# Attention softmax start-up: the first two low-half probability passes moved later on VectorE, with a second exponential buffer and a two-column reciprocal scale

A Trainium2 kernel in raw Bass, reviewed for correctness before it was run.

## The reference

~~~python
import numpy as np
import jax
import jax.numpy as jnp
def _softmax(x, axis=-1):
    return jax.nn.softmax(x, axis=axis)
def _gelu(x):
    return jax.nn.gelu(x, approximate=True)
def _silu(x):
    return jax.nn.silu(x)
def _sigmoid(x):
    return jax.nn.sigmoid(x)
def _layernorm(x, axis=-1, eps=1e-05):
    m = jnp.mean(x, axis=axis, keepdims=True)
    v = jnp.var(x, axis=axis, keepdims=True)
    return (x - m) / jnp.sqrt(v + eps)
def _scatter_add(tgt, idx, src, axis=0):
    return tgt.at[idx].add(src)
def _segment_sum(src, seg, n):
    return jax.ops.segment_sum(src, seg, n)
kernel_name = 'mk_seq_preln_d1_jaxref_r4_d938a2'
def setup_inputs(seed: int=0):
    np.random.seed(seed)
    _w = jnp.asarray
    def _L0_attn_setup():
        import jax, jax.numpy as jnp
        import numpy as np
        H = 1024
        D = H // 4
        key = jax.random.key(seed)
        k1, k2, k3, k4, k5 = jax.random.split(key, 5)
        x = jax.random.normal(k1, (4, 1024, H), dtype=jnp.float32)
        s_in = 1.0 / np.sqrt(H)
        Wqkv = jax.random.normal(k2, (H, 3 * D), dtype=jnp.float32) * s_in
        bqkv = jax.random.normal(k3, (3 * D,), dtype=jnp.float32) * 0.01
        Wo = jax.random.normal(k4, (D, H), dtype=jnp.float32) * (1.0 / np.sqrt(D))
        bo = jax.random.normal(k5, (H,), dtype=jnp.float32) * 0.01
        return {'x': x, 'Wqkv': Wqkv, 'bqkv': bqkv, 'Wo': Wo, 'bo': bo}
    _L0_attn_in = _L0_attn_setup()
    def _L0_ffn_setup():
        import jax, jax.numpy as jnp
        import numpy as np
        HID, INT, LAT, NE, K = (1024, 2048, 512, 8, 2)
        LN_EPS = 1e-05
        def _layernorm(x, gamma, beta):
            mu = jnp.mean(x, axis=-1, keepdims=True)
            var = jnp.var(x, axis=-1, keepdims=True)
            return (x - mu) * jax.lax.rsqrt(var + LN_EPS) * gamma + beta
        key = jax.random.key(seed)
        ks = jax.random.split(key, 8)
        s = lambda d: 1.0 / np.sqrt(d)
        return {'hidden_states': jax.random.normal(ks[0], (4, 512, HID), jnp.float32), 'gate_w': jax.random.normal(ks[1], (HID, NE), jnp.float32) * s(HID), 'up_w': jax.random.normal(ks[2], (HID, INT), jnp.float32) * s(HID), 'down_w': jax.random.normal(ks[3], (INT, HID), jnp.float32) * s(INT), 'fc1_w': jax.random.normal(ks[4], (HID, LAT), jnp.float32) * s(HID), 'fc2_w': jax.random.normal(ks[5], (LAT, HID), jnp.float32) * s(LAT), 'expert_w': jax.random.normal(ks[6], (LAT, LAT), jnp.float32), 'ln_gamma': jnp.ones((HID,), jnp.float32), 'ln_beta': jnp.zeros((HID,), jnp.float32)}
    _L0_ffn_in = _L0_ffn_setup()
    _d = {'L0_attn_x': _L0_attn_in['x'], 'L0_attn_Wqkv': _L0_attn_in['Wqkv'], 'L0_attn_bqkv': _L0_attn_in['bqkv'], 'L0_attn_Wo': _L0_attn_in['Wo'], 'L0_attn_bo': _L0_attn_in['bo'], 'L0_ffn_gate_w': _L0_ffn_in['gate_w'], 'L0_ffn_up_w': _L0_ffn_in['up_w'], 'L0_ffn_down_w': _L0_ffn_in['down_w'], 'L0_ffn_fc1_w': _L0_ffn_in['fc1_w'], 'L0_ffn_fc2_w': _L0_ffn_in['fc2_w'], 'L0_ffn_expert_w': _L0_ffn_in['expert_w'], 'L0_ffn_ln_gamma': _L0_ffn_in['ln_gamma'], 'L0_ffn_ln_beta': _L0_ffn_in['ln_beta']}
    _x0 = _d['L0_attn_x']
    _d['L0_attn_x'] = jax.random.normal(jax.random.fold_in(jax.random.key(seed), 1), (2, 2048, 1024), dtype=_x0.dtype)
    del _x0
    return _d
def reference(L0_attn_x, L0_attn_Wqkv, L0_attn_bqkv, L0_attn_Wo, L0_attn_bo, L0_ffn_gate_w, L0_ffn_up_w, L0_ffn_down_w, L0_ffn_fc1_w, L0_ffn_fc2_w, L0_ffn_expert_w, L0_ffn_ln_gamma, L0_ffn_ln_beta):
    def _L0_attn_ref(x, Wqkv, bqkv, Wo, bo):
        import jax, jax.numpy as jnp
        import numpy as np
        H = 1024
        D = H // 4
        B, S, C = x.shape
        d = C // 4
        qkv = jnp.einsum('bsc,cf->bsf', x, Wqkv) + bqkv
        qkv = qkv.reshape(B, S, 3, d)
        q, k, v = (qkv[:, :, 0], qkv[:, :, 1], qkv[:, :, 2])
        scale = 1.0 / jnp.sqrt(jnp.float32(d)).astype(x.dtype)
        attn = jnp.einsum('bqd,bkd->bqk', q, k) * scale
        attn = jax.nn.softmax(attn, axis=-1)
        out = jnp.einsum('bqk,bkd->bqd', attn, v)
        return jnp.einsum('bqd,dc->bqc', out, Wo) + bo
    def _L0_ffn_ref(hidden_states, gate_w, up_w, down_w, fc1_w, fc2_w, expert_w, ln_gamma, ln_beta):
        import jax, jax.numpy as jnp
        import numpy as np
        HID, INT, LAT, NE, K = (1024, 2048, 512, 8, 2)
        LN_EPS = 1e-05
        def _layernorm(x, gamma, beta):
            mu = jnp.mean(x, axis=-1, keepdims=True)
            var = jnp.var(x, axis=-1, keepdims=True)
            return (x - mu) * jax.lax.rsqrt(var + LN_EPS) * gamma + beta
        logits = jnp.einsum('bsh,he->bse', hidden_states, gate_w)
        routing_weights, selected_experts = jax.lax.top_k(logits, K)
        h = jax.nn.relu(jnp.einsum('bsh,hi->bsi', hidden_states, up_w)) ** 2
        shared_out = jnp.einsum('bsi,ih->bsh', h, down_w)
        x_latent = jnp.einsum('bsh,hl->bsl', hidden_states, fc1_w)
        expert_out = jnp.einsum('bsl,lm->bsm', x_latent, expert_w)
        moe_out = expert_out * jnp.sum(routing_weights, axis=-1, keepdims=True)
        routed_out = jnp.einsum('bsl,lh->bsh', moe_out, fc2_w)
        return _layernorm(shared_out + routed_out, ln_gamma, ln_beta)
    x = L0_attn_x
    x = x + _L0_attn_ref(_layernorm(x, axis=-1), L0_attn_Wqkv, L0_attn_bqkv, L0_attn_Wo, L0_attn_bo)
    x = x + _L0_ffn_ref(_layernorm(x, axis=-1), L0_ffn_gate_w, L0_ffn_up_w, L0_ffn_down_w, L0_ffn_fc1_w, L0_ffn_fc2_w, L0_ffn_expert_w, L0_ffn_ln_gamma, L0_ffn_ln_beta)
    return x
_drawn_inputs = setup_inputs
def setup_inputs(seed=0):
    import zlib
    import numpy as np
    out = dict(_drawn_inputs(seed))
    spreads = {'L0_ffn_ln_gamma': (1.0, 0.2), 'L0_ffn_ln_beta': (0.0, 0.1)}
    factors = {'L0_attn_bqkv': 4.043, 'L0_attn_bo': 5.323}
    for name, (base, spread) in spreads.items():
        noise = np.random.default_rng([zlib.crc32(name.encode()), seed]).standard_normal(out[name].shape)
        drawn = base * np.exp(spread * noise) if base else spread * noise
        out[name] = jnp.asarray(drawn.astype(out[name].dtype))
    for name, factor in factors.items():
        out[name] = (out[name] * factor).astype(out[name].dtype)
    return out
~~~

## The kernel before

This version passed the check below.

Parts that the change does not touch are left out, as marked.

~~~python
import concourse.bass as bass
from concourse import mybir
from contextlib import ExitStack
F32 = mybir.dt.float32
F16 = mybir.dt.float16
BF16 = mybir.dt.bfloat16
U32 = mybir.dt.uint32
ALU = mybir.AluOpType
ACT = mybir.ActivationFunctionType
AX = mybir.AxisListType
RMAX = bass.bass_isa.ReduceOp.max
HI, LO = 0, 1
PRODUCTS = ((HI, HI), (HI, LO), (LO, HI))
P = 128
BANK = 512
LN_EPS = 1e-5
LN_SHIFT = 10
FF_SHIFT = 8
QKV_SHIFT = 16
UP_SHIFT = 24
LAT_SHIFT = 16
PROB_SHIFT = 15
FUSE_SHIFT = 20
SUM_SHIFT = 2
S_QKV, S_WO, S_FC2, S_EXP, S_GATE, S_UP, S_DOWN, S_FC1 = range(8)
C_BIAS, C_EXP, C_Y, C_SHARED, C_GATE, C_ROUTED, C_SQUARE = range(7)
# ... lines 27 to 52 left out
def products(nc, out, lhs, rhs, chunks):
    last = None
    for c in range(chunks):
        for n, (a, b) in enumerate(PRODUCTS):
# ... lines 57 to 59 left out
def root_scale(dve, steps, scale, bound):
    bits = scale.bitcast(U32)
    steps.link(dve.tensor_scalar(bits, bound.bitcast(U32), 0x7F800000, None, ALU.bitwise_and))
    steps.link(dve.tensor_scalar(bits, bits, float(67 << 23), float(253 << 23), ALU.max, ALU.min))
    steps.link(dve.tensor_scalar(bits, bits, -0.5, float(409 << 22), ALU.mult, ALU.add))
    steps.link(dve.tensor_scalar(bits, bits, 0x7F800000, None, ALU.bitwise_and))
def pieces_of(a, count):
    r, c = a.shape
# ... lines 68 to 71 left out
class Arena:
    SIZE = 204 * 1024
    def __init__(self, tensor):
        self.flat = tensor
    def __call__(self, at, shape, dtype):
        size = 4 if dtype == F32 else 2
        n = 1
        for d in shape:
            n *= d
        assert at % 4 == 0 and at + n * size <= self.SIZE
        v = self.flat[:, at // 4:(at + n * size) // 4]
        v = v if dtype == F32 else v.bitcast(dtype)
        if len(shape) > 1:
            names = "abcdef"[:len(shape)]
            v = v.rearrange(f"p ({' '.join(names)}) -> p {' '.join(names)}", **dict(zip(names, shape)))
        return v
KB = 1024
AT = dict(
    qkv=0,
    wraw=0, wsq=24 * KB,
    wq=96 * KB, hT=120 * KB, x=152 * KB, hn=168 * KB, v32=184 * KB, qk32=188 * KB, raw=192 * KB,
    OT=96 * KB, o32=100 * KB, xr=104 * KB, PT=120 * KB, pp=152 * KB, p32=168 * KB, wo=176 * KB, bo=184 * KB,
    sq32=188 * KB, prep32=196 * KB, prep=200 * KB,
    c_hT=0, c_x0=16 * KB, c_hn0=24 * KB, c_hS=0, c_wlat=48 * KB, c_lat=80 * KB, c_hn=88 * KB, c_x=96 * KB, c_acc=104 * KB,
    c_rS=120 * KB, c_p32=168 * KB, c_gamma=176 * KB, c_beta=180 * KB, c_a32=184 * KB, c_r32=188 * KB,
    c_s32=(200 * KB, 184 * KB), c_xres=(28 * KB, 196 * KB),
    c_c2=16 * KB, c_eT=32 * KB, c_m32=40 * KB,
)
RING_AT = tuple(n * KB for n in (44, 64, 68, 72, 76, 32, 36, 40))
PAIRS_AT = tuple(n * KB for n in (188, 196, 152, 160, 168))
UNITS_AT = tuple(n * KB for n in (104, 108, 112, 116, 28, 184, 80, 84, 88, 92))
BANK_QK, BANK_V = 0, 4
BANK_S, BANK_O, BANK_Y = 0, 4, 5
BANKS_F, BANKS_U, BANK_G, BANKS_R = (7, 0), (0, 1, 2, 3), 7, (6, 7, 0, 1, 2, 3, 4, 5)
def attention_inputs(nc, ctx, dm, dram, keep):
    TOK, S, H, D, TB, TILES = (dm[n] for n in ("TOK", "S", "H", "D", "TB", "TILES"))
    KC = H // P
    NBLK = TOK // TB
    NQK = 2 * D // P
    assert NQK == TILES and H == 2 * BANK and NBLK % 2 == 0 and NBLK >= 4
    place, scales, consts, graw, amall = (keep[n] for n in ("place", "scales", "consts", "graw", "amall"))
    sb = lambda n, s, d: ctx.enter_context(nc.sbuf_tensor("a_" + n, s, d))
    sem = lambda n: ctx.enter_context(nc.semaphore("a_" + n))
    UP_W, REST_W, ROUNDS = 1024, 512, 4
    STEPS = TILES * ROUNDS
# ... lines 117 to 123 left out
    RAW_AT = [(b, t) for b in range(2, 7) for t in range(3)] + [(6, 3)]
    raw_step = lambda b, t: RAW_AT.index((b, t)) if (b, t) in RAW_AT else None
    RAW_FIRST = ((1, 1), (1, 3))
    assert up_d.shape[2] == UP_W and all(v.shape[2] == REST_W for v in (wo_d, fc2_d, exp_d))
    assert len(RAW_AT) == STEPS and RAW_AT[-1] == (NBLK - 2, TILES - 1)
    QKV = keep["QKV"]
# ... lines 130 to 153 left out
    tmp = sb("tmp", [P, 1], F32)
    bank, pV = keep["bank"], keep["psum"][:, BANK_V:BANK_V + TILES, 0:D]
    bias_in, gate_in = sem("bias_in"), sem("gate_in")
    wraw_in = [sem(f"wraw_in{n}") for n in range(4)]
# ... lines 158 to 188 left out
    def sync_program(sync):
# ... lines 190 to 198 left out
        def send_tile(b, u, t):
            for a, ready in ((HI, hn_hi), (LO, hn_ready)):
                hold(ready, TILES * b + t + 1)
                sync.dma_start_transpose(hT[:, u, a, :, t * P:(t + 1) * P], hn[:, t % 2, a, :]
# ... lines 203 to 228 left out
    def pool_program(pool):
        def lo_tile(b, t):
            pool.wait_ge(hn_hi, TILES * b + t + 1)
            pool.tensor_tensor(hn[:, t % 2, LO, :], x[:, t, :], hn[:, t % 2, HI, :], ALU.subtract
                               ).then_inc(hn_ready, 1)
        for t in range(2):
# ... lines 235 to 241 left out
    def act_program(act):
# ... lines 243 to 256 left out
        def evac_tile(b, t):
# ... lines 258 to 260 left out
            for dst in (qk32[:, t % 2, :], qkv_block(kind, HI, c, b)):
                nc.scalar.activation(dst, bank(BANK_QK + t), ACT.Identity, bias=bcol[:, t:t + 1],
                                     scale=2.0 ** -QKV_SHIFT).then_inc(qk_free, 1)
        def square_rest(n):
# ... lines 265 to 338 left out
    def dve_program(dve):
# ... lines 340 to 373 left out
        steps.link(dve.tensor_scalar(consts[:, C_BIAS:C_BIAS + 1], scales[:, S_QKV:S_QKV + 1],
                                     2.0 ** (LN_SHIFT - QKV_SHIFT), None, ALU.mult))
        dve.tensor_scalar(bcol[:], bcol[:], consts[:, C_BIAS:C_BIAS + 1], None, ALU.mult).then_inc(bias_scaled, 1)
        dve.tensor_scalar(brow, brow, consts[:, C_BIAS:C_BIAS + 1], None, ALU.mult).then_inc(bias_scaled, 1)
        steps.link(dve.reciprocal(tmp[:], consts[:, C_BIAS:C_BIAS + 1]))
        steps.link(dve.tensor_scalar(consts[:, C_EXP:C_EXP + 1], tmp[:], tmp[:], float(D) ** -0.5,
                                     ALU.mult, ALU.mult))
        for k in range(KC):
            dve.wait_ge(w_hi, k + 1)
            dve.scalar_tensor_tensor(wq[:, LO, k, :], wraw[:, k, :], scales[:, S_QKV:S_QKV + 1],
                                     wq[:, HI, k, :], ALU.mult, ALU.subtract).then_inc(w_split, 1)
        for t in range(2, TILES):
            norm_tile(0, t)
        dve.wait_ge(hn_ready, 2)
        for t in range(2, TILES):
            dve.wait_ge(hn_hi, t + 1)
            dve.tensor_tensor(hn[:, t % 2, LO, :], x[:, t, :], hn[:, t % 2, HI, :], ALU.subtract).then_inc(hn_ready, 1)
        dve.wait_ge(bias_scaled, 2)
        def evac_tile(b, t):
            kind, c = t // (NQK // 2), t % (NQK // 2)
            dve.wait_ge(qk_free, 2 * (NQK * b + NQK + t + 1))
            dve.tensor_tensor(qkv_block(kind, LO, c, b), qk32[:, t % 2, :], qkv_block(kind, HI, c, b), ALU.subtract
                              ).then_inc(q32_free, 1)
        def max_up(n):
# ... lines 398 to 412 left out
        def wo_scale():
            dve.wait_ge(am_all, 1)
            root_scale(dve, steps, scales[:, S_WO:S_UP + 1], amall[:, S_WO:S_UP + 1])
            dve.sem_inc(first_scales, 1)
            steps.link(dve.tensor_scalar(tmp[:], consts[:, C_BIAS:C_BIAS + 1], scales[:, S_WO:S_WO + 1], None, ALU.mult))
            steps.link(dve.reciprocal(consts[:, C_Y:C_Y + 1], tmp[:]))
        def wo_lows():
            for c in range(D // P):
                dve.wait_ge(wo_hi, c + 1)
                dve.scalar_tensor_tensor(wo[:, LO, c, :], wo32[:, c, :], scales[:, S_WO:S_WO + 1], wo[:, HI, c, :],
                                         ALU.mult, ALU.subtract).then_inc(wo_split, 1)
        def block_body(b, u, last):
# ... lines 425 to 429 left out
            for t in range(TILES):
                if not last and eager <= t + 2 < TILES:
                    norm_tile(b + 1, t + 2)
                evac_tile(b, t)
                if raw_step(b, t) is not None:
                    max_up(raw_step(b, t))
                if first_turn(b) and t == 0:
# ... lines 437 to 445 left out
    def pe_program(pe):
        def first_block():
# ... lines 448 to 451 left out
            for half in range(2):
# ... lines 453 to 471 left out
                for c in range(NQK):
                    mm = products(nc, bank(BANK_QK + c)[:, cols], lambda a, k: wq[:, a, k, c * P:(c + 1) * P],
                                  lambda a, k: hT[:, 0, a, k, cols], KC)
                    if half == 1:
# ... lines 476 to 478 left out
        def block_body(b, u, last=False):
            halves = 2 if b == 1 else 1
            for half in range(halves):
# ... lines 482 to 484 left out
                for c in range(NQK):
                    if half == 0:
                        pe.wait_ge(qk_free, 2 * (NQK * b + c + 1))
                    mm = products(nc, bank(BANK_QK + c)[:, cols], lambda a, k: wq[:, a, k, c * P:(c + 1) * P],
                                  lambda a, k: hT[:, u, a, k, cols], KC)
                    if half == halves - 1:
# ... lines 491 to 508 left out
    return programs
def attention(nc, ctx, dm, dram, keep, inputs, mix):
    TOK, S, H, D, NE = (dm[n] for n in ("TOK", "S", "H", "D", "NE"))
    INT, LAT = dm["INT"], dm["LAT"]
    DC, KCH, SB = D // P, S // P, S // BANK
    R = 2 * P
    PAIRS, PER_BATCH = TOK // R, S // R
    HALVES = H // BANK
    KC = H // P
    AHEAD, TILES_FIRST = 6, dm["TILES"]
    SCORES, PV_LAG, OUT_LAG = 2 * PAIRS, 3, 5
    MID = SCORES - 2 * AHEAD
    SQ_FROM, PREP_FROM = 4, 7
    assert PAIRS % 2 == 0 and MID >= 2 * PER_BATCH + PV_LAG and DC == 2 and HALVES == 2
    place, scales, consts, graw, gate, amall = (keep[n] for n in ("place", "scales", "consts", "graw", "gate", "amall"))
    sb = lambda n, s, d: ctx.enter_context(nc.sbuf_tensor("b_" + n, s, d))
    sem = lambda n: ctx.enter_context(nc.semaphore("b_" + n))
    QKV = keep["QKV"]
    wo = place(AT["wo"], [2, DC, H], F16)
    PT = place(AT["PT"], [2, 2, KCH, R], F16)
    p32 = place(AT["p32"], [S], F32)
    pp = place(AT["pp"], [2, 2, S], F16)
    OT = place(AT["OT"], [2, 2, DC, R], F16)
    o32 = place(AT["o32"], [DC, R], F32)
    xr = place(AT["xr"], [4, H], F32)
    bo = place(AT["bo"], [H], F32)
    sq32 = place(AT["sq32"], [2, H], F32)
    prep32 = place(AT["prep32"], [H], F32)
    prep = place(AT["prep"], [2, H], F16)
    DOWN_SQ, FC1_SQ = 16, 4
    PREPS, SQUARES = LAT // P + LAT // (2 * P), DOWN_SQ + FC1_SQ
    assert SQUARES == keep["RAW_SQUARES"]
    amax = keep["amax"]
    dpiece = sb("dpiece", [P, SQUARES], F32)
    mx = sb("mx", [P, 2, SB], F32)
    nm = sb("nm", [P, 1], F32)
    nb = sb("nb", [P, 2], F32)
    rs = sb("rs", [P, 2, SB], F32)
    tot = sb("tot", [P, 1], F32)
    rinv = sb("rinv", [P, 1], F32)
    rp = sb("rp", [P, 1], F32)
    gs = sb("gs", [P, KC, NE], F32)
    tmp = sb("tmp", [P, 1], F32)
    bank = keep["bank"]
    pO = bank(BANK_O).rearrange("p (d r) -> p d r", d=DC)
    bo_in, prep_in, prep_hi, prep_lo = (sem(n) for n in ("bo_in", "prep_in", "prep_hi", "prep_lo"))
    sq_in = [sem(f"sq_in{n}") for n in range(2)]
    am_part, am_all = keep["am_part"], keep["am_all"]
    s_ready, s_free, nb_ready = sem("s_ready"), keep["s_free"], sem("nb_ready")
    p_hi, p_free = sem("p_hi"), sem("p_free")
    pt_in = [[sem(f"pt_in{u}{t}") for t in range(2)] for u in range(2)]
    x_in = [sem(f"x_in{n}") for n in range(4)]
    x1_out = keep["x1_out"]
    pv_ready, o_free, o_hi, o_split = keep["pv_ready"], sem("o_free"), sem("o_hi"), sem("o_split")
    y_ready, y_free, x1_ready = sem("y_ready"), sem("y_free"), sem("x1_ready")
    dve_steps = sem("dve_steps")
    w_out, raws_squared = keep["w_out"], keep["raws_squared"]
    held_sp = keep["held_sp"]
    x_d = dram["x"].rearrange("(g t p) h -> g t p h", t=2, p=P)
    x1_d = dram["x1"].rearrange("(g t p) h -> g t p h", t=2, p=P)
    def tile(d, g, t):
        return d[bass.ds(g, 1), t].rearrange("a p h -> (a p) h")
    def turns(step, fuse=None, gate=None, end=None):
        for s in range(SCORES):
            step(s)
        FUSED = mix.FUSED
        if fuse:
            fuse(0, FUSED - 1)
        for s in range(SCORES, SCORES + OUT_LAG):
            step(s)
            if s == SCORES and fuse:
                fuse(FUSED - 1, FUSED)
            if s == SCORES + PV_LAG - 1 and gate:
                gate()
            if s == SCORES + PV_LAG - 1 and end:
                end()
    def sync_program(sync):
# ... lines 586 to 588 left out
        def step(s):
            g, t, v, r = s // 2, s % 2, s - PV_LAG, s - OUT_LAG
            if s < SCORES:
                if t == 0 and g >= 2:
                    hold(pv_ready, g - 1)
                for a, ready, n in ((HI, p_hi, 1), (LO, p_free, 2)):
                    hold(ready, s + n)
                    sync.dma_start_transpose(PT[:, g % 2, a, :, t * P:(t + 1) * P], pp[:, t, a, :]
                                             ).then_inc(pt_in[g % 2][t], 16)
            for n in (r - 1,) if s < SCORES - 1 else (r - 1, r) if s == SCORES - 1 else (r,):
                if n >= 0:
                    hold(x1_ready, n + 1)
                    sync.dma_start(tile(x1_d, n // 2, n % 2), xr[:, n % 4, :]).then_inc(x1_out[n % 4], 16)
            if 0 <= v < SCORES:
                hold(x1_out[v % 4], 16 * (v // 4 + 1))
                sync.dma_start(xr[:, v % 4, :], tile(x_d, v // 2, v % 2)).then_inc(x_in[v % 4], 16)
            if s == MID - 3:
                mix.sync_before(sync)
            if s == PV_LAG:
                hold(inputs.v_split, 1)
                sync.dma_start(bo, dram["bo"].rearrange("(a n) -> a n", a=1).to_broadcast([P, H])).then_inc(bo_in, 16)
            if MID <= s < SCORES and t == 1:
                mix.sync_ahead(sync, (s - MID) // 2)
        turns(step, end=lambda: mix.sync_end(sync))
# ... lines 613 to 616 left out
    exp_d = dram["expert_w"].rearrange("(j c p) n -> j p c n", c=2, p=P)
    prep_at = lambda s: (s - PREP_FROM) // 2 if PREP_FROM <= s < PREP_FROM + 2 * PREPS and (s - PREP_FROM) % 2 == 0 else None
    def pool_program(pool):
        for q in range(PREPS):
            dst = dram["ws_c"][q] if q < LAT // P else dram["ws_e"][q - LAT // P]
            pool.wait_ge(prep_lo, q + 1)
            pool.dma_start(dst.rearrange("p (h n) -> p h n", h=2), prep).then_inc(w_out, 16)
        pool.wait_ge(am_part, 2)
        pool.partition_all_reduce(keep["amall"][:, S_DOWN:S_FC1 + 1], amax[:, S_DOWN:S_FC1 + 1], P, RMAX).then_inc(am_all, 1)
    def act_program(act):
# ... lines 627 to 631 left out
        def prep_part(q):
            act.wait_ge(prep_in, 16 * (q + 1))
            if q:
                act.wait_ge(w_out, 16 * q)
            nc.scalar.activation(prep[:, HI, :], prep32, ACT.Copy, scale=prep_scale(q)).then_inc(prep_hi, 1)
        def load_prep(q):
            if q < LAT // P:
                act.dma_start(prep32, fc2_d[q]).then_inc(prep_in, 16)
            else:
                act.dma_start(prep32.rearrange("p (c n) -> p c n", n=LAT), exp_d[q - LAT // P]).then_inc(prep_in, 16)
        def load_square(q):
            act.dma_start(sq32[:, q % 2, :], down_d[q] if q < DOWN_SQ else fc1_d[q - DOWN_SQ]
                          ).then_inc(sq_in[q % 2], 16)
        def square(q):
            act.wait_ge(sq_in[q % 2], 16 * (q // 2 + 1))
            nc.scalar.activation(sq32[:, q % 2, :], sq32[:, q % 2, :], ACT.Square, accum_out=dpiece[:, q:q + 1]
                                 ).then_inc(raws_squared, 1)
        def step(s):
            g, t, v = s // 2, s % 2, s - PV_LAG
            if s < SCORES:
                act.wait_ge(nb_ready, s + 1)
                act.wait_ge(p_free, s + 1)
                for j in range(SB):
                    nc.scalar.activation(p32[:, j * BANK:(j + 1) * BANK], bank(BANK_S + j), ACT.Exp,
                                         bias=nb[:, t:t + 1], scale=consts[:, C_EXP:C_EXP + 1],
                                         accum_out=rs[:, t, j:j + 1]).then_inc(s_free, 1)
                if s >= MID:
                    mix.act_mid(act, (s - MID) // 2, t)
                if s == 2:
                    act.wait_ge(*inputs.all_qk)
                    for q in range(2):
                        load_square(q)
                    load_prep(0)
                if prep_at(s) is not None:
                    prep_part(prep_at(s))
                elif prep_at(s - 1) is not None and prep_at(s - 1) < PREPS - 1:
                    act.wait_ge(prep_lo, prep_at(s - 1) + 1)
                    load_prep(prep_at(s - 1) + 1)
                q = s - SQ_FROM
                if 0 <= q < SQUARES:
                    square(q)
                    if q + 2 < SQUARES:
                        act.wait_ge(raws_squared, q + 1)
                        load_square(q + 2)
            if 0 < v < SCORES and v % 2 == 1:
                p = v // 2
                act.wait_ge(pv_ready, p + 1)
                act.wait_ge(o_split, p + 1)
                nc.scalar.activation(o32, pO, ACT.Copy, scale=2.0 ** -PROB_SHIFT).then_inc(o_free, 1)
                act.wait_ge(o_free, p + 2)
                nc.scalar.activation(OT[:, p % 2, HI, :, :], o32, ACT.Copy).then_inc(o_hi, 1)
        turns(step, fuse=lambda a, b: mix.act_fuse(act, a, b))
    def dve_program(dve):
        steps = Steps(dve, dve_steps)
        dve.sem_inc(p_free, 1)
        dve.sem_inc(o_split, 1)
        dve.sem_inc(y_free, HALVES)
        col = lambda c: scales[:, c:c + 1]
        def prep_low(q):
            c = S_FC2 if q < LAT // P else S_EXP
            dve.wait_ge(prep_hi, q + 1)
            dve.scalar_tensor_tensor(prep[:, LO, :], prep32, col(c), prep[:, HI, :], ALU.mult, ALU.subtract
                                     ).then_inc(prep_lo, 1)
        def last_bounds():
# ... lines 696 to 698 left out
        def last_scales():
            dve.wait_ge(am_all, 2)
            root_scale(dve, steps, scales[:, S_DOWN:S_FC1 + 1], keep["amall"][:, S_DOWN:S_FC1 + 1])
            steps.link(dve.tensor_scalar(scales[:, S_UP:S_FC1 + 1], scales[:, S_UP:S_FC1 + 1], 2.0 ** -SUM_SHIFT, None,
                                         ALU.mult))
        def gate_parts():
            steps.link(dve.tensor_scalar(gs[:], graw[:], col(S_GATE), None, ALU.mult))
            steps.link(dve.tensor_copy(gate[:, :, 0:NE], gs[:]))
            dve.tensor_tensor(gate[:, :, NE:2 * NE], gs[:], gate[:, :, 0:NE], ALU.subtract
                              ).then_inc(keep["gate_split"], 1)
        def last_consts():
# ... lines 710 to 712 left out
            def inverse(c):
                steps.link(dve.reciprocal(con(c), tmp[:]))
            steps.link(dve.tensor_scalar(tmp[:], col(S_GATE), 2.0 ** FF_SHIFT, None, ALU.mult))
            inverse(C_GATE)
            times(col(S_FC1), col(S_EXP), 2.0 ** (FF_SHIFT - LAT_SHIFT - FUSE_SHIFT))
            times(tmp[:], col(S_FC2))
            inverse(C_ROUTED)
            times(col(S_UP), col(S_UP), 2.0 ** (2 * (FF_SHIFT - UP_SHIFT)))
            times(tmp[:], col(S_DOWN))
            steps.link(dve.tensor_scalar(con(C_ROUTED), con(C_ROUTED), tmp[:], None, ALU.mult))
            inverse(C_SHARED)
            steps.link(dve.tensor_scalar(con(C_SQUARE), con(C_SHARED), con(C_SHARED), None, ALU.mult))
        def late(n, t):
            if (n, t) == (TILES_FIRST, 0):
                last_bounds()
            elif (n, t) == (TILES_FIRST, 1):
                gate_parts()
            elif (n, t) == (TILES_FIRST + 1, 0):
                last_scales()
            elif (n, t) == (TILES_FIRST + 1, 1):
                last_consts()
        def add_bias(r):
            row = xr[:, r % 4, :]
            if r == 0:
                dve.wait_ge(bo_in, 16)
            dve.wait_ge(y_free, HALVES * (r + 2))
            dve.tensor_tensor(row, row, bo, ALU.add).then_inc(x1_ready, 1)
        def step(s):
            g, t, v, r = s // 2, s % 2, s - PV_LAG, s - OUT_LAG
            if s == MID:
                mix.dve_before(dve)
            if s < SCORES:
                for j in range(SB):
                    dve.wait_ge(s_ready, s * SB + j + 1)
                    steps.done(dve.tensor_reduce(mx[:, t, j:j + 1], bank(BANK_S + j), AX.X, ALU.max))
                steps.wait()
                steps.link(dve.tensor_reduce(nm[:], mx[:, t, :], AX.X, ALU.max, negate=True))
                dve.tensor_scalar(nb[:, t:t + 1], nm[:], consts[:, C_EXP:C_EXP + 1], None, ALU.mult
                                  ).then_inc(nb_ready, 1)
                if s == 2:
                    inputs.dve_last(dve, steps)
                if r > 0:
                    add_bias(r - 1)
                if prep_at(s - 1) is not None:
                    prep_low(prep_at(s - 1))
                if s >= MID:
                    mix.dve_mid(dve, (s - MID) // 2, t)
                    late((s - MID) // 2, t)
                dve.wait_ge(s_free, (s + 2) * SB)
                steps.link(dve.tensor_reduce(tot[:], rs[:, t, :], AX.X, ALU.add))
                steps.link(dve.reciprocal(rinv[:], tot[:]))
                steps.link(dve.tensor_scalar(rp[:], rinv[:], 2.0 ** PROB_SHIFT, None, ALU.mult))
                if g:
                    dve.wait_ge(pt_in[1 - g % 2][t], 32 * ((g + 1) // 2))
                dve.tensor_scalar(pp[:, t, HI, :], p32, rp[:], None, ALU.mult).then_inc(p_hi, 1)
            if r >= 0:
                dve.wait_ge(x_in[r % 4], 16 * (r // 4 + 1))
                for h in range(HALVES):
                    half = xr[:, r % 4, h * BANK:(h + 1) * BANK]
                    dve.wait_ge(y_ready, HALVES * r + h + 1)
                    dve.scalar_tensor_tensor(half, bank(BANK_Y + h), consts[:, C_Y:C_Y + 1], half,
                                             ALU.mult, ALU.add).then_inc(y_free, 1)
            if 0 < v < SCORES and v % 2 == 1:
                p = v // 2
                dve.wait_ge(o_hi, p + 1)
                dve.tensor_tensor(OT[:, p % 2, LO, :, :], o32, OT[:, p % 2, HI, :, :], ALU.subtract
                                  ).then_inc(o_split, 1)
            if s < SCORES:
                dve.wait_ge(p_hi, s + 1)
                dve.scalar_tensor_tensor(pp[:, t, LO, :], p32, rp[:], pp[:, t, HI, :],
                                         ALU.mult, ALU.subtract).then_inc(p_free, 1)
            if s >= SCORES - 1:
                add_bias(r)
        turns(step, fuse=lambda a, b: mix.dve_fuse(dve, a, b))
    def pe_program(pe):
        pe.wait_ge(*inputs.most_qk)
        def scores_of(kind, a, c, batch, col, n):
            return QKV[:, bass.ds(batch, 1), bass.ds(kind * (4 * S) + (2 * a + c) * S + col, n)].rearrange(
                "p a n -> p (a n)")
        def step(s):
            g, t, v, r = s // 2, s % 2, s - PV_LAG, s - OUT_LAG
            if s == 2:
                pe.wait_ge(*inputs.all_qk)
            if s < SCORES:
                batch = g // PER_BATCH
                for j in range(SB):
                    if s == 0:
                        pe.wait_ge(*inputs.qk_read(j))
                    pe.wait_ge(s_free, s * SB + j + 1)
                    products(nc, bank(BANK_S + j),
                             lambda a, c: scores_of(0, a, c, batch, (g % PER_BATCH) * R + t * P, P),
                             lambda a, c: scores_of(1, a, c, batch, j * BANK, BANK), DC).then_inc(s_ready, 1)
                if s < 3:
                    inputs.pe_last(pe, s)
            if r >= 0:
# ... lines 808 to 810 left out
                for h in range(HALVES):
                    pe.wait_ge(y_free, HALVES * r + h + 1)
                    products(nc, bank(BANK_Y + h), lambda a, c: OT[:, p % 2, a, c, r % 2 * P:(r % 2 + 1) * P],
                             lambda a, c: wo[:, a, c, h * BANK:(h + 1) * BANK], DC).then_inc(y_ready, 1)
            if 0 <= v < SCORES:
                p, d = v // 2, v % 2
                if d == 0:
# ... lines 818 to 828 left out
                if d == DC - 1:
                    last.then_inc(pv_ready, 1)
        turns(step, fuse=lambda a, b: mix.pe_fuse(pe, a, b, (SCORES + 1) * SB), gate=lambda: mix.pe_gate(pe, 0))
    return Programs(sync_program, pool_program, act_program, dve_program, pe_program)
def mixture(nc, ctx, dm, dram, keep):
    TOK, S, H, TB, TILES, INT, LAT, NE = (dm[n] for n in ("TOK", "S", "H", "TB", "TILES", "INT", "LAT", "NE"))
    KC, JU, JL, LC = H // P, INT // P, LAT // P, LAT // P
    NBLK, HALVES = TOK // TB, H // BANK
    PAIRS = TOK // (2 * P)
    FUSED = LC * HALVES
    CP, LP = JU // 2, JL // 2
    UP = CP + LP
    HT, HALF = TILES // 2, TB // 2
    RING = len(RING_AT)
    PER_M = CP // 2
    PER_U = 4
    U_SLOTS = PER_U * UP
    SLOTS = U_SLOTS + 7 * PER_M
    KH = KC // 2
    assert HALVES == 2 and TILES == 4 and NE == 8 and JL == 4 and KH * P == BANK
    place, consts, scales, gate, bank, psum = (keep[n] for n in ("place", "consts", "scales", "gate", "bank", "psum"))
    pv_ready, x1_out, gate_split, w_out, raws_squared = (keep[n] for n in (
        "pv_ready", "x1_out", "gate_split", "w_out", "raws_squared"))
    RAW_SQUARES = keep["RAW_SQUARES"]
    sb = lambda n, s, d: ctx.enter_context(nc.sbuf_tensor("c_" + n, s, d))
    sem = lambda n: ctx.enter_context(nc.semaphore("c_" + n))
# ... lines 855 to 857 left out
    OWN, SUM = 3, 4
    M1, M2, M6, M7, M5, M3, M4 = range(7)
    LEFT = {M1: A11 - 1, M2: A12 - 1, M3: OWN + S4, M4: A22 - 1, M5: OWN + S1, M6: OWN + S2, M7: OWN + S3}
    RIGHT = {M1: B11, M2: B21, M3: B22, M4: T4, M5: T1, M6: T2, M7: T3}
# ... lines 862 to 864 left out
    U_LOADS = (slice(V11, Z2 + 1, Z2 - V11), slice(V12, Z3 + 1, Z3 - V12), slice(Z1, Z1 + 1), slice(V22, Z4 + 1, Z4 - V22))
    U_PRODUCTS = (((G11, 0), (Y2, 1)), ((G21, 0), (Y3, 1)), ((Y1, 0),), ((Y4, 1), (G22, 0)))
    ring = [place(at, [2 * 2 * BANK], F16) for at in RING_AT]
    w1 = [w.rearrange("p (h a k n) -> p h a k n", h=2, a=2, n=P) for w in ring]
    w2 = [w.rearrange("p (h a n) -> p h a n", h=2, a=2) for w in ring]
    pairs = [place(at, [2, 2, BANK], F32) for at in PAIRS_AT]
    units = [place(at, [2, 2, BANK], F16) for at in UNITS_AT]
    hT = place(AT["c_hT"], [2, KC, TB], F16)
    hS = place(AT["c_hS"], [2, OWN + SUM, KH, HALF], F16)
# ... lines 874 to 878 left out
    r32 = place(AT["c_r32"], [2, 4, HALF], F32)
    p32 = place(AT["c_p32"], [2, 4, HALF], F32)
    s32 = [place(at, [SUM, HALF], F32) for at in AT["c_s32"]]
    a32 = place(AT["c_a32"], [2, TB], F32)
    eT = place(AT["c_eT"], [2, LC, LAT], F16)
    c2 = place(AT["c_c2"], [LC, 2, H], F16)
    m32 = place(AT["c_m32"], [2, BANK], F32)
    x0 = place(AT["c_x0"], [2, H], F32)
    hn0 = place(AT["c_hn0"], [2, 2, H], F16)
    x = place(AT["c_x"], [4, BANK], F32)
    hn = place(AT["c_hn"], [2, SUM, BANK], F16)
    xres = [place(at, [H], F32) for at in AT["c_xres"]]
    gamma = place(AT["c_gamma"], [H], F32)
# ... lines 892 to 906 left out
    first, second = slice(0, HT), slice(HT, TILES)
    cols2, cols1 = slice(0, BANK), slice(BANK, H)
    c11, c12, c21, c22 = (acc[:, second, cols1], acc[:, second, cols2], acc[:, first, cols1], acc[:, first, cols2])
    product_banks = lambda m: psum[:, HT * (m % 4):HT * (m % 4) + HT, :]
    u_bank = lambda p, q: bank(PER_U * (p % 2) + q)
    u_half = lambda p, q: u_bank(p, q).rearrange("p (c n) -> p c n", c=2)
    pG = bank(BANK_G)[:, 0:TILES * 2 * NE].rearrange("p (t e) -> p t e", t=TILES)
    e_in, c2_in, gb_in = sem("e_in"), sem("c2_in"), sem("gb_in")
    pair_in = [sem(f"pair_in{s}") for s in range(len(PAIRS_AT))]
# ... lines 916 to 942 left out
    PLAIN_TILES = JU + JL
    FIRST_SLOTS = PLAIN_TILES + JU
    FIRST_PAIRS = FIRST_SLOTS // 2
    FIRST_FREED = 2 * JL + JU + 2 * JL
    FREED = UP + LP
    ADDS = 3
    SUMMED = 4 * CP + 2 * SUM
    ADDED = 7
    R_TILES = TILES * HALVES
    AT_ONCE = 4
    LATE_PAIRS, LATE_AT = 2, 2
    PARTS_AT, STATS_AT, DIFFERENCES_AT = (UP + 1, 13, 16, 17), 14, (13, 16)
    IN_TIME = FIRST_PAIRS - LATE_PAIRS
    STAGE_OF = [0, 1, 2, 3] * 3 + [4, 0, 1, 2, 3, 4]
    UNIT_OF = [0, 1, 2, 3] * (UP // 2) + [4, 5] * (IN_TIME - UP) + [6, 7, 8, 9]
# ... lines 958 to 960 left out
    UNIT_SEMS = 4
    units_out = lambda s, n: 16 * len(range(s, n, UNIT_SEMS))
    ORDER = (0, 2, 1, 3)
    D0_LAST = (3, 0, 1, 2)
    r_order = lambda i: D0_LAST if i == 0 else (2, 3, 0, 1)
    R_EARLY = 2
    PARTS = (OWN, SUM, OWN, SUM)
# ... lines 968 to 1268 left out
    def act_program(act):
# ... lines 1270 to 1287 left out
        def first_body():
            gate_logits(0)
            for p in range(FIRST_PAIRS):
                if p < CP:
                    act.wait_ge(own_lo, p + 1)
                for u in range(2):
                    n = 2 * p + u
                    if p < CP:
                        act.wait_ge(slot_used, n + 1)
                        nc.scalar.activation(p32[:, p % 2].rearrange("p (u h) n -> p u (h n)", u=2)[:, u],
                                             bank(BANKS_U[n % 4]), ACT.Relu, scale=2.0 ** -UP_SHIFT).then_inc(u_free, 1)
                    elif p < UP:
                        act.wait_ge(slot_used, n + 1)
# ... lines 1301 to 1306 left out
                if p < CP:
                    act.wait_ge(u_free, 2 * JL + 2 * p + 2)
                    nc.scalar.activation(p32[:, p % 2], p32[:, p % 2], ACT.Square).then_inc(squared, 1)
                    act.wait_ge(squared, p + 1)
                    nc.scalar.activation(rP[:, p, HI], p32[:, p % 2], ACT.Copy).then_inc(own_hi, 1)
                if p == 0:
                    for n in range(4):
# ... lines 1314 to 1389 left out
    NORM, NORM_S, ROUTE, OUT = 4, 3, 1 + TILES + 1, 5
    BEFORE = 2
# ... lines 1392 to 1397 left out
    def norm_rows(dve, steps, t):
# ... lines 1399 to 1405 left out
        dve.wait_ge(hn_hi, t + 1)
        dve.tensor_tensor(hn0[:, s, LO, :], x0[:, s, :], hn0[:, s, HI, :], ALU.subtract).then_inc(hn_ready, 1)
    def dve_before(dve):
        steps = Steps(dve, dve_steps)
# ... lines 1410 to 1427 left out
    def dve_fuse(dve, start, end):
        steps = Steps(dve, dve_steps)
        steps.at(BEFORE + NORM * TILES + start)
        for m in range(start, end):
            c, h = m // HALVES, slice(m % HALVES * BANK, (m % HALVES + 1) * BANK)
            dve.wait_ge(f_free, m + 3)
            steps.link(dve.tensor_scalar(wlat[:, c, HI, h], m32[:, m % 2, :], 1.0, None, ALU.mult))
            dve.tensor_tensor(wlat[:, c, LO, h], m32[:, m % 2, :], wlat[:, c, HI, h], ALU.subtract).then_inc(f_split, 1)
            if m >= FUSED - AT_ONCE:
                split_lo(dve, m - FUSED + AT_ONCE)
# ... lines 1438 to 1450 left out
    def dve_program(dve):
# ... lines 1452 to 1459 left out
        PER_BLOCK = ROUTE + TILES * (NORM_S + OUT)
# ... lines 1461 to 1470 left out
        def next_part(i, r):
            n = PARTS[r]
            dve.wait_ge(hn_hi, TILES * (i + 1) + r + 1)
            dve.tensor_tensor(hn[:, LO, 0:n], x[:, 4 - n:], hn[:, HI, 0:n], ALU.subtract).then_inc(hn_ready, 1)
        def routing(i, last):
            steps.at(start + i * PER_BLOCK + (0 if last else 2 * NORM_S))
# ... lines 1477 to 1503 left out
        def first_body():
            for p in range(FIRST_PAIRS):
# ... lines 1506 to 1513 left out
                if p < CP:
                    dve.wait_ge(own_hi, p + 1)
                    dve.tensor_tensor(rP[:, p, LO], p32[:, p % 2], rP[:, p, HI], ALU.subtract).then_inc(own_lo, 1)
                if p < IN_TIME:
                    for u in range(2):
# ... lines 1519 to 1745 left out
def program(nc, x, Wqkv, bqkv, Wo, bo, gate_w, up_w, down_w, fc1_w, fc2_w, expert_w, ln_gamma, ln_beta, out):
    B, S, H = x.shape
    D, INT, LAT, NE = Wo.shape[0], up_w.shape[1], fc1_w.shape[1], gate_w.shape[1]
    TOK = B * S
    dm = dict(TOK=TOK, S=S, H=H, D=D, INT=INT, LAT=LAT, NE=NE, TB=BANK, TILES=BANK // P)
    dram = dict(
# ... lines 1752 to 1754 left out
        x1=nc.dram_tensor("x1", [TOK, H], F32).ap(),
        ws_in=nc.dram_tensor("ws_in", [(INT + LAT) // (2 * P), P, 7 * H], F16).ap(),
        ws_out=nc.dram_tensor("ws_out", [INT // (2 * P), P, 7 * H], F16).ap(),
        ws_c=nc.dram_tensor("ws_c", [LAT // P, P, 2 * H], F16).ap(),
        ws_e=nc.dram_tensor("ws_e", [LAT // (2 * P), P, 2 * 2 * LAT], F16).ap(),
    )
    with ExitStack() as ctx:
        sb = lambda n, s, d: ctx.enter_context(nc.sbuf_tensor(n, s, d))
        sem = lambda n: ctx.enter_context(nc.semaphore(n))
        arena = sb("arena", [P, Arena.SIZE // 4], F32)
        place = Arena(arena)
        psum = ctx.enter_context(nc.psum_tensor("psum", [P, 8, BANK], F32))
# ... lines 1767 to 1799 left out
_PRE = "L0_"
_INS = ["attn_x", "attn_Wqkv", "attn_bqkv", "attn_Wo", "attn_bo", "ffn_gate_w", "ffn_up_w", "ffn_down_w", "ffn_fc1_w",
        "ffn_fc2_w", "ffn_expert_w", "ffn_ln_gamma", "ffn_ln_beta"]
def kernel(**inputs):
# ... lines 1804 to 1809 left out
    for name in _INS:
        a = _np.ascontiguousarray(inputs[_PRE + name])
        arrays[f"in_{name}"] = a
        args.append(nc.dram_tensor(f"in_{name}", a.shape, _mybir.dt.from_np(a.dtype), kind="ExternalInput").ap())
    shape = arrays["in_attn_x"].shape
    args.append(nc.dram_tensor("out_0", shape, _mybir.dt.float32, kind="ExternalOutput").ap())
# ... lines 1816 to 1819 left out
~~~

## The change

At the start of the attention phase, the change takes VectorE's low-half split of the first two softmax tiles off the path that ScalarE waits on. Tile 1's exponentials go to a second 8 KB buffer, `p32_one`, laid over the `xr` rows that are loaded only later. ScalarE can then run tile 1's Exp without waiting for tile 0's split. `low_part(0)` and `low_part(1)` run after the next tile's `nb_ready`, and `rp` gets one column per tile parity so that the delayed split still has its scale. From tile 2 on, the old order returns.

~~~diff
--- before.py
+++ after.py
@@ -90,9 +90,9 @@
     qkv=0,
     wraw=0, wsq=24 * KB,
     wq=96 * KB, hT=120 * KB, x=152 * KB, hn=168 * KB, v32=184 * KB, qk32=188 * KB, raw=192 * KB,
     OT=96 * KB, o32=100 * KB, xr=104 * KB, PT=120 * KB, pp=152 * KB, p32=168 * KB, wo=176 * KB, bo=184 * KB,
-    sq32=188 * KB, prep32=196 * KB, prep=200 * KB,
+    sq32=188 * KB, prep32=196 * KB, prep=200 * KB, p32_one=112 * KB,
     c_hT=0, c_x0=16 * KB, c_hn0=24 * KB, c_hS=0, c_wlat=48 * KB, c_lat=80 * KB, c_hn=88 * KB, c_x=96 * KB, c_acc=104 * KB,
     c_rS=120 * KB, c_p32=168 * KB, c_gamma=176 * KB, c_beta=180 * KB, c_a32=184 * KB, c_r32=188 * KB,
     c_s32=(200 * KB, 184 * KB), c_xres=(28 * KB, 196 * KB),
     c_c2=16 * KB, c_eT=32 * KB, c_m32=40 * KB,
@@ -526,8 +526,11 @@
     QKV = keep["QKV"]
     wo = place(AT["wo"], [2, DC, H], F16)
     PT = place(AT["PT"], [2, 2, KCH, R], F16)
     p32 = place(AT["p32"], [S], F32)
+    p32_one = place(AT["p32_one"], [S], F32)
+    p32_of = lambda s: p32_one if s == 1 else p32
+    LATE_LOWS = 2
     pp = place(AT["pp"], [2, 2, S], F16)
     OT = place(AT["OT"], [2, 2, DC, R], F16)
     o32 = place(AT["o32"], [DC, R], F32)
     xr = place(AT["xr"], [4, H], F32)
@@ -545,9 +548,9 @@
     nb = sb("nb", [P, 2], F32)
     rs = sb("rs", [P, 2, SB], F32)
     tot = sb("tot", [P, 1], F32)
     rinv = sb("rinv", [P, 1], F32)
-    rp = sb("rp", [P, 1], F32)
+    rp = sb("rp", [P, 2], F32)
     gs = sb("gs", [P, KC, NE], F32)
     tmp = sb("tmp", [P, 1], F32)
     bank = keep["bank"]
     pO = bank(BANK_O).rearrange("p (d r) -> p d r", d=DC)
@@ -649,11 +652,11 @@
         def step(s):
             g, t, v = s // 2, s % 2, s - PV_LAG
             if s < SCORES:
                 act.wait_ge(nb_ready, s + 1)
-                act.wait_ge(p_free, s + 1)
+                act.wait_ge(p_free, 1 if s < LATE_LOWS else 2 if s == LATE_LOWS else s + 1)
                 for j in range(SB):
-                    nc.scalar.activation(p32[:, j * BANK:(j + 1) * BANK], bank(BANK_S + j), ACT.Exp,
+                    nc.scalar.activation(p32_of(s)[:, j * BANK:(j + 1) * BANK], bank(BANK_S + j), ACT.Exp,
                                          bias=nb[:, t:t + 1], scale=consts[:, C_EXP:C_EXP + 1],
                                          accum_out=rs[:, t, j:j + 1]).then_inc(s_free, 1)
                 if s >= MID:
                     mix.act_mid(act, (s - MID) // 2, t)
@@ -730,8 +733,13 @@
             elif (n, t) == (TILES_FIRST + 1, 0):
                 last_scales()
             elif (n, t) == (TILES_FIRST + 1, 1):
                 last_consts()
+        def low_part(s):
+            t = s % 2
+            dve.wait_ge(p_hi, s + 1)
+            dve.scalar_tensor_tensor(pp[:, t, LO, :], p32_of(s), rp[:, t:t + 1], pp[:, t, HI, :],
+                                     ALU.mult, ALU.subtract).then_inc(p_free, 1)
         def add_bias(r):
             row = xr[:, r % 4, :]
             if r == 0:
                 dve.wait_ge(bo_in, 16)
@@ -748,8 +756,10 @@
                 steps.wait()
                 steps.link(dve.tensor_reduce(nm[:], mx[:, t, :], AX.X, ALU.max, negate=True))
                 dve.tensor_scalar(nb[:, t:t + 1], nm[:], consts[:, C_EXP:C_EXP + 1], None, ALU.mult
                                   ).then_inc(nb_ready, 1)
+                if 0 < s <= LATE_LOWS:
+                    low_part(s - 1)
                 if s == 2:
                     inputs.dve_last(dve, steps)
                 if r > 0:
                     add_bias(r - 1)
@@ -760,12 +770,12 @@
                     late((s - MID) // 2, t)
                 dve.wait_ge(s_free, (s + 2) * SB)
                 steps.link(dve.tensor_reduce(tot[:], rs[:, t, :], AX.X, ALU.add))
                 steps.link(dve.reciprocal(rinv[:], tot[:]))
-                steps.link(dve.tensor_scalar(rp[:], rinv[:], 2.0 ** PROB_SHIFT, None, ALU.mult))
+                steps.link(dve.tensor_scalar(rp[:, t:t + 1], rinv[:], 2.0 ** PROB_SHIFT, None, ALU.mult))
                 if g:
                     dve.wait_ge(pt_in[1 - g % 2][t], 32 * ((g + 1) // 2))
-                dve.tensor_scalar(pp[:, t, HI, :], p32, rp[:], None, ALU.mult).then_inc(p_hi, 1)
+                dve.tensor_scalar(pp[:, t, HI, :], p32_of(s), rp[:, t:t + 1], None, ALU.mult).then_inc(p_hi, 1)
             if r >= 0:
                 dve.wait_ge(x_in[r % 4], 16 * (r // 4 + 1))
                 for h in range(HALVES):
                     half = xr[:, r % 4, h * BANK:(h + 1) * BANK]
@@ -776,12 +786,10 @@
                 p = v // 2
                 dve.wait_ge(o_hi, p + 1)
                 dve.tensor_tensor(OT[:, p % 2, LO, :, :], o32, OT[:, p % 2, HI, :, :], ALU.subtract
                                   ).then_inc(o_split, 1)
-            if s < SCORES:
-                dve.wait_ge(p_hi, s + 1)
-                dve.scalar_tensor_tensor(pp[:, t, LO, :], p32, rp[:], pp[:, t, HI, :],
-                                         ALU.mult, ALU.subtract).then_inc(p_free, 1)
+            if LATE_LOWS <= s < SCORES:
+                low_part(s)
             if s >= SCORES - 1:
                 add_bias(r)
         turns(step, fuse=lambda a, b: mix.dve_fuse(dve, a, b))
     def pe_program(pe):
~~~

## The check

The check is the build for the chip, then a run in the instruction-level simulator with its race detector on. The run must end, and the outputs must be finite and agree with the reference within bounds. The ways it can end:

A. it passes
B. a data race: two accesses to the same memory (SBUF, PSUM or DRAM) that nothing orders, a PSUM bank conflict among them
C. a semaphore race: a wait that different increments can meet, or an increment or clear that is not ordered with a wait and can change what the wait sees
D. deadlock or hang: instructions wait on each other for ever, whether the build finds the cycle, the simulator stops, or the run times out
E. NaN or inf turns up in an output or on the way
F. wrong values: finite, but they differ from the reference by more than the check allows
G. a read of memory that was never written or still holds another tile's data, or an access out of bounds
H. the build refuses the kernel: no space, an operand or instruction that the hardware rules do not allow, or a check of the builder such as low-precision accumulation
I. the chip stops the program with an error

## The review, before the run

**`p32_one` against what lies at 112–120 KB (most risk).** `p32_one=112 * KB` with `[S]` in F32 is 8 KB, so it covers 112–120 KB. Two other tenants own those bytes.

- *`xr`* (104–120 KB): rows 2 and 3 are the overlap. Their first writers are the sync DMAs at v = 2 and 3, so s = 5 and 6. Sync at s = 5 has already passed `hold(p_free, 7)`, and `p_free` reaches 7 only after `low_part(5)`. The read of `p32_one` by `low_part(1)` is therefore ordered before. Safe.
- *`wq`* (96–120 KB): `[2, KC, 3D]` in F16 is 2·8·768·2 B = 24 KB. The size agrees with `wraw=0, wsq=24 * KB` and with the write of `wq[:, LO, k, :]` from `wraw[:, k, :]`. The LO half is 108–120 KB at 1.5 KB per k, so `p32_one` covers part of k = 2 and all of k = 3..7.

The question is when PE last reads `wq`. PE runs `if s < 3: inputs.pe_last(pe, s)`, so a remainder of the projection phase runs inside attention steps 0, 1 and 2. Its body is not shown, but three lines point to the last block's V projection:
- `inputs.dve_last(dve, steps)` runs at s == 2.
- `hold(inputs.v_split, 1)` guards the load of `bo` over `v32`.
- `pV` sits in banks 4–7, clear of the score banks 0–3.

That projection multiplies `hT` by the V columns of `wq`, both halves and every k.

In the old code every overlay of `wq` came late enough. `xr` row 0 loads at s = 3 behind `hold(p_free, 5)`, which follows `dve_last`. `OT` and `o32` are first written at s = 4.

Now ScalarE writes `p32_of(1)` at s = 1. Its waits are `nb_ready >= 2`, `p_free >= 1` (met by the initial increment) and program order. `nb_ready` 2 follows VectorE's reads of the tile 1 scores, which PE produces *before* `pe_last(pe, 1)`. Nothing makes ScalarE wait for `pe_last(1)`, so its reads of `wq` LO and the Exp writes are unordered.

`pe_last(2)` is worse placed. PE's scores for s = 2 wait `s_free >= 9..12`, which needs tile 1's Exp. It would therefore read V weights already replaced by exponentials, giving wrong V or even NaN bit patterns. The race at step 1 should be reported first.

**`p_free` counts.** The start value is 1 and each low part adds 1. ScalarE at s = 2 waits for 2, so `low_part(0)` is done and `p32` is free. At s = 3 it waits for 4, so `low_part(2)` is done. Later tiles use s + 1 as before. Each tile gets exactly one low part: `0 < s <= 2` covers 0 and 1, and `LATE_LOWS <= s` covers the rest. Sound.

**`rp`.** Column 0 is written at s = 0, read by `low_part(0)` in step 1 and rewritten in step 2. Column 1 is read by `low_part(1)` in step 2 and rewritten in step 3. The writes go through `steps.link`. Safe.

**`rs`, `nb`.** Both are indexed by parity. Exp(2) rewrites `rs[:, 0]` only after `low_part(0)`, which comes after the `tot` reduction of tile 0. Safe.

**`pp` and `PT`.** Writing `pp[:, 0, HI]` at s = 2 waits `pt_in[0][0] >= 32`. Both transposes can issue, because `low_part(0)` ran in step 1. Step 3 needs `low_part(1)`, done in step 2. `PT[:, 1]`, over `hT`'s second half, is still written only after `p_hi >= 3`, hence after `dve_last`. Safe.

**Deadlock.** VectorE step 1 needs scores 1, which need Exp(0). `low_part(0)` then waits only on `p_hi >= 1`. No cycle.

**Shapes and build.** `rp[:, t:t + 1]` is [P, 1]. The arena bound holds. Semaphore values stay monotone.

**Least trust:** `p32_one=112 * KB` together with the relaxed ScalarE wait at s = 1, against `inputs.pe_last(pe, 1)`.

Chances: A 8%, B 83%, C 1%, D 1%, E 2%, F 4%, G 1%, H 0%, I 0%.

Forecast: B

## The result

The version failed with a data race.

~~~text
RaceCondition: Single-core race (core 0)
WRITE(arena) without proper synchronization with prior op READ(arena) which is PE instruction #1737, but this WRITE is only synchronized with PE instructions through #1729.
Prior Instruction I-11695 :  PE Matmult out=[dt.float32@psum_set+3072:[[4096, 128], [1, 256]]] in=[dt.float16@arena_set+57344:[[104448, 128], [1, 256]], dt.float16@arena_set+70912:[[104448, 128], [1, 128]]] start_tensor_calc=False stop_tensor_calc=False tile_size=(128, 128) tile_position=(0, 0) 
Current Instruction I-4159 : ACT Activation wait:S[b_p_free]>=1 out=[dt.float32@arena_set+28672:[[52224, 128], [1, 512]], dt.float32@b_rs_set+4:[[8, 128], [1, 1]]] in=[dt.float32@psum_set:[[4096, 128], [1, 512]], dt.float32@b_nb_set+1:[[2, 128], [1, 1]], dt.float32@consts_set+1:[[8, 128], [1, 1]], 0] func=ActivationFunctionType.Exp  update:S[s_free]++1
~~~

## The repair

A later version passed the same check. Against the failing version:

~~~diff
--- before.py
+++ after.py
@@ -85,19 +85,19 @@
             names = "abcdef"[:len(shape)]
             v = v.rearrange(f"p ({' '.join(names)}) -> p {' '.join(names)}", **dict(zip(names, shape)))
         return v
 KB = 1024
 AT = dict(
     qkv=0,
     wraw=0, wsq=24 * KB,
     wq=96 * KB, hT=120 * KB, x=152 * KB, hn=168 * KB, v32=184 * KB, qk32=188 * KB, raw=192 * KB,
     OT=96 * KB, o32=100 * KB, xr=104 * KB, PT=120 * KB, pp=152 * KB, p32=168 * KB, wo=176 * KB, bo=184 * KB,
-    sq32=188 * KB, prep32=196 * KB, prep=200 * KB, p32_one=112 * KB,
+    sq32=188 * KB, prep32=196 * KB, prep=200 * KB, p32_one=188 * KB,
     c_hT=0, c_x0=16 * KB, c_hn0=24 * KB, c_hS=0, c_wlat=48 * KB, c_lat=80 * KB, c_hn=88 * KB, c_x=96 * KB, c_acc=104 * KB,
     c_rS=120 * KB, c_p32=168 * KB, c_gamma=176 * KB, c_beta=180 * KB, c_a32=184 * KB, c_r32=188 * KB,
     c_s32=(200 * KB, 184 * KB), c_xres=(28 * KB, 196 * KB),
     c_c2=16 * KB, c_eT=32 * KB, c_m32=40 * KB,
 )
 RING_AT = tuple(n * KB for n in (44, 64, 68, 72, 76, 32, 36, 40))
 PAIRS_AT = tuple(n * KB for n in (188, 196, 152, 160, 168))
 UNITS_AT = tuple(n * KB for n in (104, 108, 112, 116, 28, 184, 80, 84, 88, 92))
 BANK_QK, BANK_V = 0, 4
@@ -648,26 +648,27 @@
         def square(q):
             act.wait_ge(sq_in[q % 2], 16 * (q // 2 + 1))
             nc.scalar.activation(sq32[:, q % 2, :], sq32[:, q % 2, :], ACT.Square, accum_out=dpiece[:, q:q + 1]
                                  ).then_inc(raws_squared, 1)
         def step(s):
             g, t, v = s // 2, s % 2, s - PV_LAG
             if s < SCORES:
                 act.wait_ge(nb_ready, s + 1)
                 act.wait_ge(p_free, 1 if s < LATE_LOWS else 2 if s == LATE_LOWS else s + 1)
+                if s == 1:
+                    act.wait_ge(*inputs.all_qk)
                 for j in range(SB):
                     nc.scalar.activation(p32_of(s)[:, j * BANK:(j + 1) * BANK], bank(BANK_S + j), ACT.Exp,
                                          bias=nb[:, t:t + 1], scale=consts[:, C_EXP:C_EXP + 1],
                                          accum_out=rs[:, t, j:j + 1]).then_inc(s_free, 1)
                 if s >= MID:
                     mix.act_mid(act, (s - MID) // 2, t)
-                if s == 2:
-                    act.wait_ge(*inputs.all_qk)
+                if s == 3:
                     for q in range(2):
                         load_square(q)
                     load_prep(0)
                 if prep_at(s) is not None:
                     prep_part(prep_at(s))
                 elif prep_at(s - 1) is not None and prep_at(s - 1) < PREPS - 1:
                     act.wait_ge(prep_lo, prep_at(s - 1) + 1)
                     load_prep(prep_at(s - 1) + 1)
                 q = s - SQ_FROM
~~~

## Which parts matter

Each of these was run through the same check:

- only the part of the repair at lines 94 to 94 (from `sq32=188 * KB, prep32=196 * KB, prep=200 * KB, p32_one=112 * KB,`) of the failing version: failed with a data race, as before
- only the part of the repair at lines 657 to 657 (from `for j in range(SB):`) of the failing version: failed with a data race, as before
- only the part of the repair at lines 663 to 664 (from `if s == 2:`) of the failing version: failed with a data race, as before
- the repair without its part at lines 94 to 94 (from `sq32=188 * KB, prep32=196 * KB, prep=200 * KB, p32_one=112 * KB,`) of the failing version: failed with a data race, as before
- the repair without its part at lines 657 to 657 (from `for j in range(SB):`) of the failing version: passed the check
- the repair without its part at lines 663 to 664 (from `if s == 2:`) of the failing version: failed with a data race, as before

## Why

**The fault.** `p32_one=112 * KB` puts the new 8 KB exponential buffer at 112–120 KB. `wq=96 * KB` occupies 96–120 KB and is still in use when attention starts. PE runs `inputs.pe_last(pe, s)` in steps 0, 1 and 2, and that work still reads `wq`.

**The writer.** Its output is `arena_set+28672` in float32, and 28672 · 4 B is 112 KB, the first byte of `p32_one`. `b_rs_set+4` and `b_nb_set+1` give t = 1 and j = 0. The wait `S[b_p_free]>=1` exists only for s < 2. So this is the first Exp of step 1.

**The reader.** Its moving operand is `arena_set+57344` in float16, also 112 KB, 256 columns wide.
- That is 16 KB into `wq`. With a 12 KB half and 1.5 KB per k, it is the LO half, k = 2, starting at column 512: the V columns.
- The stationary operand, at 70912 · 2 B = 138.5 KB, is `hT` with u = 1, HI, k = 2, token tile 2.
- The output, `+3072`, is bank 6, which is `BANK_V` + 2.

It is a (HI, LO) product of a V projection.

**The order.** Exp(1) waits for `nb_ready` 2. VectorE raises it after reducing all four score banks of step 1, so the Exp is ordered after those score matmuls. PE issues `pe_last(pe, 1)` after them, and nothing ties ScalarE to it.

The numbers fit. If #1729 is the last score matmul and each matmul takes one number, #1730 opens the V product. The (HI, LO) term at k = 2 is then its eighth matmul, #1737. It is also the first in the product to touch bytes of `p32_one`. The relaxed `p_free` wait is not at fault; the address is.

**What the repair does.** The runs show that two parts are needed and that together they are enough.
- `p32_one=188 * KB` takes the buffer off `wq`. It now shares 188–196 KB with `sq32`.
- `if s == 3:` delays the first two `load_square` DMAs, which fill `sq32`. At s = 2, ScalarE has waited only for `p_free` 2, so `low_part(1)` may still be reading `p32_one`. At s = 3 it waits for `p_free` 4, which comes after `low_part(2)` and so after `low_part(1)`.

Moving the buffer alone raced, and so did the repair without the later loads. Moving the loads alone raced because `p32_one` stayed on `wq`. This is a cure: the overlap with `wq` is gone, and the one with `sq32` is ordered by a semaphore.

The third part, `act.wait_ge(*inputs.all_qk)` at s == 1, is not needed to pass the check. The repair without it passed, so that version has no `all_qk` wait in ScalarE's attention steps. `qk32` also lies at 188 KB, and `raw` starts at 192 KB. Program order and `nb_ready` probably cover their last uses, but the code for that is left out.

**Not settled.** The race messages of the partial runs are not printed, so the `sq32` race in the first of them is read from the code. The body of `pe_last` is left out, so how V tiles fall to its three calls is inferred.

## On a chip

Yes, it can do harm: the skill page "Trainium Architecture — The Big Picture" says the engines run in parallel, meet only through semaphores, and that unsynchronised access to the same memory is a real hazard. At step 1 the damage depends on timing. Any V matmul left in `pe_last(pe, 2)` that reads the LO half at k = 2 or above would read overwritten weights every time, because PE's step 2 scores wait for `s_free` 9 to 12, which needs Exp(1); this rests on the code, was not run, and assumes that call still reads `wq`.

## The review in hindsight

The forecast was right, and so was the cause. The deciding step was to find `wq` as a second tenant of 112–120 KB instead of stopping at `xr`, the one whose rows load late. The review sized `wq` from its shape: "The LO half is 108–120 KB at 1.5 KB per k, so `p32_one` covers part of k = 2 and all of k = 3..7." The tool's address falls on exactly the k = 2 part.

The second step was to ask for the last reader and not the last writer. From `if s < 3: inputs.pe_last(pe, s)` it inferred that PE still reads `wq`, since the body is not shown. It then listed ScalarE's waits at s = 1 and saw that `nb_ready` 2 reaches no further than the score matmuls placed before `pe_last(pe, 1)`. That is the gap the message states between #1729 and #1737.

It also separated the unordered step 1 from step 2, where the overwrite is ordered and the values would simply be wrong. It correctly put the race first. Its count of two tenants left out the mixture phase's `c_acc` (104–120 KB) and its `UNITS_AT` slots at 112 and 116 KB, which played no part in this failure. The runs show no flaw in the rest of the argument.

## What to carry to other kernels

When a change places a new buffer over an arena, list every tenant of those bytes with sizes worked out from the shapes, and find the last reader and the last writer of each, work deferred from an earlier phase included. Then name the wait that puts the first new write after both; a semaphore raised from an earlier instruction of the same engine does not cover what the engine issues afterwards. Repeat this for the new address and for its next tenant: here moving the buffer alone still raced, and the loads that reuse its space had to move too.
